# A change to a kernel

A Trainium2 kernel in raw Bass. Each change is traced through the code before it is run; then its result is given, and at the end why.

## The inputs

From the reference program:

~~~python
kernel_name = 'mk_prb_d2_jaxref_r8_79d5a0'
~~~

The reference program's inputs, by name, type and shape:

~~~text
L0_attn_hidden_states: float32 [1, 1024, 512]
L0_attn_Wq: float32 [512, 512]
L0_attn_Wkv: float32 [512, 32]
L0_attn_Wo: float32 [512, 512]
L0_ffn_qweight: int32 [8, 512, 16]
L0_ffn_lut4: float32 [512, 16]
L0_ffn_lut8: float32 [512, 256]
L0_ffn_bias: float32 [512]
L1_attn_wq: float32 [4096, 512]
L1_attn_wk: float32 [1024, 512]
L1_attn_wv: float32 [1024, 512]
L1_attn_wo: float32 [512, 4096]
L1_ffn_gate_w: float32 [1376, 512]
L1_ffn_up_w: float32 [1376, 512]
L1_ffn_down_w: float32 [512, 1376]
L1_ffn_gate_a: float32 [16, 512]
L1_ffn_gate_b: float32 [1376, 16]
L1_ffn_up_a: float32 [16, 512]
L1_ffn_up_b: float32 [1376, 16]
L1_ffn_down_a: float32 [16, 1376]
L1_ffn_down_b: float32 [512, 16]
~~~

## The kernel

This version passes the check below. Parts that the changes do not touch are left out, as marked.

~~~python
from contextlib import ExitStack
import concourse.bass as bass
from concourse import mybir
ALU = mybir.AluOpType
ACT = mybir.ActivationFunctionType
AX = mybir.AxisListType
F32 = mybir.dt.float32
F32R = mybir.dt.float32r
BF16 = mybir.dt.bfloat16
I32 = mybir.dt.int32
P = 128
S, D = 1024, 512
ST, DT, BLK = S // P, D // P, 512
NB = S // BLK
EARLY = 6
EPS = 1e-5
H0, HD0 = 32, 16
# ... lines 18 to 28 stand in the diff
FH, RANK = 1376, 16
FT = -(-FH // P)
FLAST = FH - (FT - 1) * P
RS, RROWS = 32, 96
BEGIN = 2 * P
class Count:
    def __init__(self, sem):
        self.sem, self.n = sem, 0
    def inc(self, ins, by=1):
        ins.then_inc(self.sem, by)
        self.n += by
        return self.n
def products(pe, out, left, right, first, last):
    (lh, ll), (rh, rl) = left, right
    pe.matmul(out, lh, rh, start=first, stop=False)
    pe.matmul(out, lh, rl, start=False, stop=False)
    return pe.matmul(out, ll, rh, start=False, stop=last)
def build(nc, a):
    ctx = ExitStack()
    with ctx:
        def sb(name, shape, dt):
            return ctx.enter_context(nc.sbuf_tensor(name, shape, dt))
        keep = {
            "resid": sb("resid", [P, ST, D], F32),
            "xth": sb("xth", [P, DT, S], F32R),
            "xtl": sb("xtl", [P, DT, S], F32R),
            "identf": sb("identf", [P, P], F32),
# ... lines 56 to 65 left out
class Norm:
    def __init__(self, nc, ctx, keep, name, xn, bank):
        def sb(n, shape, dt=F32):
            return ctx.enter_context(nc.sbuf_tensor(name + n, shape, dt))
        def sem(n):
            return ctx.enter_context(nc.semaphore(name + n))
        self.x, self.xn, self.bank = keep["resid"], xn, bank
        self.xth, self.xtl, self.identf = keep["xth"], keep["xtl"], keep["identf"]
# ... lines 74 to 76 left out
        self.step = sem("norm_step")
        self.veps_ready, self.sd_ready = sem("veps_ready"), sem("sd_ready")
        self.xn_ready, self.turned = sem("xn_ready"), sem("turned")
        self.high_ready, self.low_ready = sem("high_ready"), sem("low_ready")
    def vector(self, nc, dve, arrived, meanwhile=lambda: None):
        step = Count(self.step)
        for st in range(ST):
# ... lines 84 to 86 left out
        for st in range(ST):
# ... lines 88 to 109 left out
        for st in range(ST):
# ... lines 111 to 116 left out
    def tensor(self, nc, pe, tiles):
        for st in tiles:
            pe.wait_ge(self.xn_ready, st + 1)
            for c in range(DT):
                last = nc.tensor.transpose(self.bank(st)[:, c * P:(c + 1) * P], self.xn[:, st, c * P:(c + 1) * P], self.identf[:])
            last.then_inc(self.turned, 1)
# ... lines 123 to 126 left out
        for st in range(ST):
# ... lines 128 to 130 left out
def tri(t):
    return P * t * (t + 1) // 2
# ... lines 133 to 140 left out
def layer0(nc, a, keep):
    ctx = ExitStack()
    with ctx:
        def sb(name, shape, dt=F32):
            return ctx.enter_context(nc.sbuf_tensor(name, shape, dt))
        def sem(name):
            return ctx.enter_context(nc.semaphore(name))
        resid, xth, xtl = keep["resid"], keep["xth"], keep["xtl"]
        identf, identb, masku = keep["identf"], keep["identb"], keep["masku"]
        ps = ctx.enter_context(nc.psum_tensor("ps0", [P, 8, 512], F32))
# ... lines 151 to 158 stand in the diff
        credit = sb("credit", [1, 1])
        qstack = sb("qstack", [P, H0, S], BF16)
        kstack = sb("kstack", [P, tri(ST)], BF16)
        wqh, wql = sb("wqh", [P, DT, D], F32R), sb("wql", [P, DT, D], F32R)
        wlh, wll = wqh, wql
        wl = sb("wl", [P, DT, D])
        vaug = sb("vaug", [P, ST, 32])
        negm = sb("negm", [P, 2, H0])
        mrows = sb("mrows", [H0, 3, P], BF16)
        acc_sb, rden = sb("acc_sb", [P, P]), sb("rden", [P, 4])
        biasb = sb("biasb", [P, D])
        mrest = biasb[0:H0, 0:P]
# ... lines 171 to 178 stand in the diff
            wkv = sbe("wkv", [P, DT, 2 * HD0])
# ... lines 180 to 193 stand in the diff
            rbits = rare.enter_context(nc.sbuf_tensor("rbits", [P, DT * D], I32))
            rhot = rare.enter_context(nc.sbuf_tensor("rhot", [P, D], F32))
            rsum = rare.enter_context(nc.sbuf_tensor("rsum", [P, D], F32))
        x_in = [sem(f"x_in{i}") for i in range(4)]
        const_in, wkv_in, wq_in, wo_in = sem("const_in"), sem("wkv_in"), sem("wq_in"), sem("wo_in")
        aux_in, qw_in, lut_in, bias_in = sem("aux_in"), sem("qw_in"), sem("lut_in"), sem("bias_in")
        esq_ready, mask_ready = sem("esq_ready"), sem("mask_ready")
        wk_high, wk_low, wq_high, wq_low, wo_high, wo_low = (sem(n) for n in ("wk_high", "wk_low", "wq_high", "wq_low", "wo_high", "wo_low"))
        k_ps, v_ps, q_ps = sem("k_ps"), sem("v_ps"), sem("q_ps")
# ... lines 203 to 215 stand in the diff
        any_turned, any_step, flag_ready = sem("any_turned"), sem("any_step"), sem("flag_ready")
        rare_step, rare_w, rare_turned, rare_split, rare_y, rare_used = (
# ... lines 218 to 225 stand in the diff
        def m_bank(t, j):
# ... lines 227 to 244 stand in the diff
        def lead(t):
            return min(t + 1, 3 if t >= LATE else 2)
        def place(t, kt, odd):
            return kt % 4 if t >= LATE else (odd * (t + 1) + kt) % 2
        def distance(t, hg, kt):
            return 2 if t < LATE or (isinstance(hg, int) and hg == 0 and kt < 2) else 4
        def groups(eng, t, step):
            step(t, 0, 0, (t, 1, 1))
            with eng.Fori(0, 2) as pair:
                step(t, pair * 2 + 1, 1, (t, pair * 2 + 2, 0))
                step(t, pair * 2 + 2, 0, (t, pair * 2 + 3, 1))
            for hg in range(5, HG0 - 1):
                step(t, hg, hg % 2, (t, hg + 1, 1 - hg % 2))
            step(t, HG0 - 1, 1, (t + 1, 0, 0) if t + 1 < ST else None)
        MORE = 2
        def maxima_beside(t, hg):
            if isinstance(hg, int) and hg >= HG0 - MORE:
                return (t + 2, hg - (HG0 - MORE)) if t + 2 < ST else None
            return (t + 1, hg + MORE) if t + 1 < ST else None
        def turns_maxima(t, hg):
            return isinstance(hg, int) and hg == HG0 - MORE and t + 1 < ST
        @block.sync
        def _(sp):
            for i in range(4):
                sp.dma_start(resid[:, 2 * i:2 * i + 2, :], a["x"].rearrange("(t p) d -> p t d", p=P)[:, 2 * i:2 * i + 2, :]).then_inc(x_in[i], 16)
            sp.dma_start(identf[:], a["identf"]).then_inc(const_in, 16)
            sp.dma_start(identb[:], a["identb"]).then_inc(const_in, 16)
            sp.dma_start(masku[:], a["masku"]).then_inc(const_in, 16)
# ... lines 273 to 346 stand in the diff
                width = (t + 1) * P
                for c0 in range(0, width, 512):
                    w = min(512, width - c0)
                    diag = c0 + w == width
                    pe.matmul(ps[:, b0 + c0 // 512, 0:w], qstack[0:K_ROWS, h, t * P:(t + 1) * P],
                              kstack[0:K_ROWS, tri(t) + c0:tri(t) + c0 + w], start=True, stop=not diag)
# ... lines 353 to 355 left out
            def m_turn(t):
                pe.wait_ge(m_free, H0 * (t + 1) + MCREDIT)
                if t:
                    pe.wait_ge(m_split, 3 * t)
                    pe.wait_ge(head_done, HG0 * t - MORE)
# ... lines 361 to 414 left out
            def turn(t, hg):
                u = hg + (HG0 * t - 1)
                pe.wait_ge(acc_copied, u + 1)
                if not (isinstance(u, int) and u == 0):
                    pe.wait_ge(head_done, u + 1)
                pe.wait_ge(m_split, 3 * min(t + (2 if isinstance(hg, int) and hg >= HG0 - MORE else 1), ST))
# ... lines 421 to 441 stand in the diff
            last.then_inc(wl_turned, 1)
            def turn_att(t):
                pe.wait_ge(head_done, HG0 * ST + 1)
                if t >= 2:
                    pe.wait_ge(att_low, t - 1)
                for c in range(DT):
                    last = nc.tensor.transpose(ps[:, 6 + t % 2, c * P:(c + 1) * P], xn[:, t, c * P:(c + 1) * P], identf[:])
# ... lines 449 to 468 left out
            with pe.If(some > 0):
# ... lines 470 to 475 left out
                for t in range(ST):
                    if t >= 2:
                        pe.wait_ge(rare_used, 2 * t - 2)
                    for c in range(DT):
                        last = products(pe, ps[:, 6 + t % 2, :], (xth[:, c, t * P:(t + 1) * P], xtl[:, c, t * P:(t + 1) * P]),
# ... lines 481 to 483 left out
        def _(act):
            act.wait_ge(wkv_in, 16)
            nc.scalar.activation(wkh[:, :, 0:AUX].rearrange("p c (r d) -> p c r d", r=7),
                                 wkv[:, :, 0:HD0].unsqueeze(2).to_broadcast([P, DT, 7, HD0]), ACT.Copy).then_inc(wk_high, 1)
            nc.scalar.activation(wkh[:, :, AUX:P], wkv[:, :, HD0:2 * HD0], ACT.Copy).then_inc(wk_high, 1)
# ... lines 489 to 530 stand in the diff
                at = place(t, kt, odd)
                if not (isinstance(n, int) and n < 2):
                    act.wait_ge(av_done, n + 1 - distance(t, hg, kt))
                nc.scalar.activation(pt[:, at, :], ps[:, TB[at], :], ACT.Exp).then_inc(exp_done, 1)
            def unit_group(t, hg, odd, following):
# ... lines 536 to 541 left out
                        exponential(nt, nhg, k, nodd)
                act.wait_ge(av_done, unit(t, hg, t + 1))
                if not (t == 0 and isinstance(hg, int) and hg == 0):
                    act.wait_ge(acc_turned, hg + HG0 * t)
                nc.scalar.activation(acc_sb[:], ps[:, ACCB, 0:P], ACT.Copy).then_inc(acc_copied, 1)
# ... lines 547 to 553 stand in the diff
                if t == 1:
                    act.wait_ge(wo_in, 16)
                    for c in range(DT):
                        nc.scalar.activation(woh[:, c, :], woraw[:, c, :], ACT.Copy).then_inc(wo_high, 1)
            act.wait_ge(wl_turned, 1)
            for c in range(DT):
                nc.scalar.activation(wlh[:, c, :], bank(c), ACT.Copy).then_inc(wl_high, 1)
            for t in range(ST):
# ... lines 562 to 564 left out
                nc.scalar.activation(atth[:, t % 2, :, :], bank(6 + t % 2).rearrange("p (c s) -> p c s", c=DT), ACT.Copy).then_inc(att_high, 1)
        @block.vector
        def _(dve):
# ... lines 568 to 572 left out
            def split_wkv():
                dve.wait_ge(wk_high, 2)
                nc.vector.tensor_tensor(wkl[:, :, 0:AUX].rearrange("p c (r d) -> p c r d", r=7),
                                        wkv[:, :, 0:HD0].unsqueeze(2).to_broadcast([P, DT, 7, HD0]),
                                        wkh[:, :, 0:AUX].bitcast(F32).rearrange("p c (r d) -> p c r d", r=7), ALU.subtract).then_inc(wk_low, 1)
                nc.vector.tensor_tensor(wkl[:, :, AUX:P], wkv[:, :, HD0:2 * HD0], wkh[:, :, AUX:P].bitcast(F32), ALU.subtract).then_inc(wk_low, 1)
            norm.vector(nc, dve, lambda e, st: e.wait_ge(x_in[st // 2], 16), split_wkv)
            def parts(src, scale, n, part0, part1, part2):
                dve.wait_ge(kq_part[0], n + 1)
                if n >= 2:
                    dve.wait_ge(kq_part[2], n - 1)
                nc.vector.scalar_tensor_tensor(out=rest[:, n % 2, :], in0=src, scalar=scale, in1=part0,
                                               op0=ALU.mult, op1=ALU.subtract).then_inc(kq_rest, 1)
# ... lines 586 to 661 stand in the diff
                width = (t + 1) * P
                nc.vector.tensor_reduce(negm[:, t % 2, bass.ds(h, 1)], ps[:, m_bank(t, j):m_bank(t, j) + 4 // m_slots(t), :].rearrange("p b c -> p (b c)")[:, 0:width],
                                        AX.X, ALU.max, negate=True).then_inc(m_free, 1)
            def maxima(t, hg, js=range(4)):
                for j in js:
                    head_max(t, hg * 4 + j, j)
            def split_max(t):
# ... lines 669 to 671 left out
                src = ps[0:H0, TURNB, 0:P]
                nc.vector.tensor_copy(mrows[:, 0, :], src).then_inc(m_split, 1)
                dve.wait_ge(m_split, 3 * t + 1)
                nc.vector.tensor_tensor(mrest, src, mrows[:, 0, :], ALU.subtract).then_inc(any_step, 1)
# ... lines 676 to 679 left out
            def normalise(t, hg):
                u = hg + (HG0 * t - 1)
                dve.wait_ge(acc_turned, u + 1)
                src = ps[:, TURNB, 0:P].rearrange("p (h d) -> p h d", h=4)
                nc.vector.reciprocal(rden[:], src[:, :, HD0]).then_inc(norm_step, 1)
                dve.wait_ge(norm_step, u + 1)
                if isinstance(hg, int) and hg == 0:
                    dst = xn[:, t - 1, (H0 - 4) * HD0:H0 * HD0]
                else:
                    dst = xn[:, t, bass.ds(hg * 64 - 64, 64)]
                nc.vector.tensor_tensor(dst.rearrange("p (h d) -> p h d", h=4), src[:, :, 0:HD0],
                                        rden[:].unsqueeze(2).to_broadcast([P, 4, HD0]), ALU.mult).then_inc(head_done, 1)
            dve.wait_ge(xb_ready, ST)
            with dve.Fori(0, HG0) as hg:
                maxima(0, hg)
# ... lines 695 to 700 stand in the diff
                    maxima(*beside, (0,))
                if turns_maxima(t, hg):
                    split_max(t + 1)
                if beside:
# ... lines 705 to 712 stand in the diff
                with dve.Fori(1, 5) as hg:
                    group(t, hg)
                for hg in range(5, HG0):
                    group(t, hg)
            normalise(ST, 0)
            dve.wait_ge(wl_turned, 1)
            for c in range(DT):
                dve.wait_ge(wl_high, c + 1)
                nc.vector.tensor_tensor(wll[:, c, :], bank(c), wlh[:, c, :].bitcast(F32), ALU.subtract).then_inc(wl_low, 1)
# ... lines 722 to 740 left out
            with dve.If(some > 0):
# ... lines 742 to 769 left out
                for c in range(DT):
                    nc.vector.tensor_copy(wlh[:, c, :], bank(c)).then_inc(rare_split, 1)
                    dve.wait_ge(rare_split, 2 * c + 1)
                    nc.vector.tensor_tensor(wll[:, c, :], bank(c), wlh[:, c, :].bitcast(F32), ALU.subtract).then_inc(rare_split, 1)
                for t in range(ST):
# ... lines 775 to 777 left out
                    nc.vector.tensor_tensor(rsum[:], ps[:, 6 + t % 2, :], xn[:, t, :], ALU.add).then_inc(rare_used, 1)
                    dve.wait_ge(rare_used, 2 * t + 1)
                    dve.wait_ge(x1_ready, ST)
                    nc.vector.copy_predicated(resid[:, t, :], masks[:, t:t + 1].to_broadcast([P, D]), rsum[:]).then_inc(rare_used, 1)
                dve.wait_ge(rare_used, 2 * ST)
                for t in range(ST):
                    next_stats(t)
        @block.gpsimd
# ... lines 786 to 817 stand in the diff
PT_RING, W_RING, RAW_RING = 4, 3, 2
AHEAD = 3
NPAIR, NUNIT, NHEADS = len(PAIRS), len(UNITS), 2 * len(PAIRS)
NCHUNK, NFILL = 2 + G1, NB * (2 + G1)
ROT_STEPS = 4 + 9
NTOK = len(PAIRS) // 2
def group_steps(more):
    turns = [("turn", u) for u in range(NUNIT)]
    main = [[] for _ in PAIRS]
    for u, (j, k) in enumerate(UNITS):
# ... lines 828 to 831 left out
    for j in range(NPAIR):
# ... lines 833 to 841 left out
        if more and j >= NPAIR - 2:
            half = NFILL // 2
# ... lines 844 to 875 left out
def layer1(nc, a, keep):
    ctx = ExitStack()
    with ctx:
        def sb(name, shape, dt=F32):
            return ctx.enter_context(nc.sbuf_tensor(name, shape, dt))
        def sem(name):
            return ctx.enter_context(nc.semaphore(name))
        resid, xth, xtl = keep["resid"], keep["xth"], keep["xtl"]
        identf, identb, masku = keep["identf"], keep["identb"], keep["masku"]
        ps = ctx.enter_context(nc.psum_tensor("ps1", [P, 8, 512], F32))
        def bank(b):
            return ps[:, b % 8, :]
# ... lines 888 to 891 left out
        wh, wl = sb("wh", [P, W_RING, BLK], F32R), sb("wl1", [P, W_RING, BLK], F32R)
        woh, wol = sb("woh1", [P, G1, D], F32R), sb("wol1", [P, G1, D], F32R)
# ... lines 894 to 897 left out
        norm = Norm(nc, ctx, keep, "l1_", None, bank)
        with ExitStack() as early:
            norm.xn = early.enter_context(nc.sbuf_tensor("xn1", [P, ST, D], F32))
        with ExitStack() as late:
            def sbl(name, shape, dt=F32):
                return late.enter_context(nc.sbuf_tensor(name, shape, dt))
# ... lines 904 to 914 left out
        bank_filled, high_ready, low_ready, av_unit = sem("bank_filled"), sem("bk_high"), sem("bk_low"), sem("av_unit")
        o_high, o_low, y_added = sem("o_high"), sem("o_low"), sem("y_added")
        next_in = [sem(f"next_in{i}") for i in range(3)]
        k0_init, waited, low_rank_zero = sem("k0_init"), sem("waited"), sem("low_rank_zero")
# ... lines 919 to 937 left out
        def walk(eng, step, lag=0, late_step=None, before_last=lambda: None):
# ... lines 939 to 965 left out
        def _(sp):
            def load(c, g, k):
                r = k % RAW_RING
                src = a["w1"][g, c] if c < NCHUNK else a["wo1"][g, c - NCHUNK]
# ... lines 970 to 979 left out
            def group(g, chunks):
                for k in range(chunks):
                    sp.wait_ge(w_split, g * CHUNKS + (NCHUNK + k - RAW_RING + 1))
                    if k < G1:
                        load(NCHUNK + k, g, k)
                    else:
                        load(k - G1, g + 1, k)
# ... lines 987 to 1118 left out
        def _(act):
# ... lines 1120 to 1151 left out
            def late_step(s, g):
                kind, n = s
                if kind in ("qk", "qknext"):
# ... lines 1155 to 1158 left out
                    src = qk_banks(n)[:, 0:(t + 1) * P] if t else pbuf(n)
# ... lines 1160 to 1164 left out
        def _(dve):
# ... lines 1166 to 1173 left out
            def rope(f, g):
# ... lines 1175 to 1180 left out
                cols = slice(f % NB * BLK, (f % NB + 1) * BLK)
                src = bank(f % 4)
# ... lines 1183 to 1237 left out
        def _(pool):
# ... lines 1239 to 1243 left out
            def rotated(f, gg):
# ... lines 1245 to 1254 left out
                cols = slice(f % NB * BLK, (f % NB + 1) * BLK)
# ... lines 1256 to 1295 left out
def load_chunk(sp, a, raw, j, par, which, n, arrived):
    k = 3 * par + which
    if which < 2:
        name = "gate" if which == 0 else "up"
        src = a[name + "_last"] if n < P else a[name + "_main"][j]
        sp.dma_start(raw[:, k, 0:DT * n], src).then_inc(arrived, 16)
    else:
        src = a["down_main"][j] if n == P else a["down_last"]
        sp.dma_start(raw[0:n, k, :], src).then_inc(arrived, 16)
def gated(nc, a, keep):
    ctx = ExitStack()
    with ctx:
        def sb(name, shape, dt=F32):
            return ctx.enter_context(nc.sbuf_tensor(name, shape, dt))
        def sem(name):
            return ctx.enter_context(nc.semaphore(name))
        resid, xth, xtl = keep["resid"], keep["xth"], keep["xtl"]
        ps = ctx.enter_context(nc.psum_tensor("ps2", [P, 8, 512], F32))
        raw, low0 = keep["raw"], keep["rot"]
        wh, wl = sb("wh2", [P, 6, BLK], F32R), sb("wl2", [P, 6, BLK], F32R)
        sg, hid = sb("sg", [P, NB, BLK]), sb("hid", [P, NB, BLK])
        hidh, hidl = sb("hidh", [P, 2, S], F32R), sb("hidl", [P, 2, S], F32R)
        araw, identf = keep["araw"], keep["identf"]
# ... lines 1319 to 1325 left out
        waited = sem("waited2")
# ... lines 1327 to 1336 left out
        A_TILES = ((4, 0, 4), (5, 4, 8), (4, 8, 12), (5, 12, 16), (4, 16, 19))
# ... lines 1338 to 1368 left out
        def _(pe):
            pe.sem_inc(down_filled, 1)
            def turn_a(i):
                bank, c0, c1 = A_TILES[i]
# ... lines 1373 to 1451 left out
        def _(act):
            nc.scalar.activation(*spread(0, 2 * DT), ACT.Copy).then_inc(gu_spread, 1)
            def high_a(i):
                bank, c0, c1 = A_TILES[i]
# ... lines 1456 to 1500 left out
        def _(dve):
# ... lines 1502 to 1507 left out
            def split_a(i):
                bank, c0, c1 = A_TILES[i]
                dve.wait_ge(a_high, i + 1)
                part = sta[RS:2 * RS, c0 * P:c1 * P]
# ... lines 1512 to 1514 left out
            def add(j, which):
# ... lines 1516 to 1555 left out
        def _(pool):
# ... lines 1557 to 1566 left out
            def hidden(j):
                n, par = rows(j), j % 2
                for b in range(NB):
                    pool.wait_ge(hid_high, 2 * j + (b + 1))
                    cols = slice(b * BLK, (b + 1) * BLK)
# ... lines 1572 to 1582 left out
def _constants():
    import numpy as np
    bf = mybir.dt.np(BF16)
    def parts(v):
        v = np.asarray(v, np.float32)
        p0 = v.astype(bf)
        p1 = (v - p0.astype(np.float32)).astype(bf)
        return [p0, p1, (v - p0.astype(np.float32) - p1.astype(np.float32)).astype(bf)]
# ... lines 1591 to 1607 left out
    sel = np.zeros((P, 8, 3, AUX), bf)
# ... lines 1609 to 1655 left out
~~~

## The check

Each version is built for the chip and then run in the instruction-level simulator with its race detector on. The run must end, and the outputs must be finite and agree with the reference within bounds. A version can fail by a data race, a semaphore race, a deadlock, NaN or inf, wrong values, a read of memory that it has not written, or a refusal by the build. The simulator fills memory that was never written with NaN and refuses most reads of bytes that still belong to an earlier tile.

## Change 1, to the kernel above

~~~diff
--- before.py
+++ after.py
@@ -18,11 +18,13 @@
 HG0 = H0 // 4
 AUX, K_ROWS, T_ROWS = 112, 121, 124
 QPARTS = (0, 1, 0, 1, 0, 1, 2)
+QT = H0 * HD0 // P
+NQ = QT * NB
+QRING = 4
 KPARTS = (0, 0, 1, 1, 2, 2, 0)
 PT0 = 4
-CODES_AT = (1, 1, 2, 2, 2, 2, 1, 5)
 NPLANE, WORDS, CODES_L, CODES_H = 8, 16, 16, 256
-CUT = D * (D // P) // HG0
+NIBBLES = 8
 EST_T = 64.0
 H1, KV1, HD1 = 32, 8, 128
 G1 = H1 // KV1
@@ -151,8 +153,8 @@
         def bank(b):
             return ps[:, b % 8, :]
         xn = sb("xn0", [P, ST, D])
-        bits = xn[:, 0:DT, :].rearrange("p c n -> p (c n)").bitcast(I32)
         woraw = xn[:, DT:2 * DT, :]
+        bits = woraw.rearrange("p c n -> p (c n)").bitcast(I32)
         norm = Norm(nc, ctx, keep, "l0_", xn, bank)
         esq, enorm, maskf, masks = sb("esq", [P, ST]), sb("enorm", [P, ST]), sb("maskf", [P, 1]), sb("masks", [P, ST], I32)
         flag = sb("flag", [1, 1], I32)
@@ -171,8 +173,8 @@
         qw = sb("qw", [P, NPLANE, DT, WORDS], I32)
         lutl = sb("lutl", [P, DT, CODES_L])
         idx = sb("idx", [P, DT * D], BF16)
-        onehot = sb("onehot", [P, 2, CUT])
-        lut2 = sb("lut2", [P, CODES_L, HG0])
+        onehot = sb("onehot", [P, D])
+        nibble = sb("nibble", [P, 2], I32)
         with ExitStack() as early:
             def sbe(name, shape, dt=F32):
                 return early.enter_context(nc.sbuf_tensor(name, shape, dt))
@@ -180,14 +182,14 @@
             vrows = sbe("vrows", [P, S])
             wkh, wkl = sbe("wkh", [P, DT, P], F32R), sbe("wkl", [P, DT, P], F32R)
             rest = sbe("rest", [P, 2, BLK])
-            parts_sb = [sbe(f"part{i}", [P, 2, S], BF16) for i in range(3)]
-            sel = sbe("sel", [P, 8, 3, AUX], BF16)
+            kparts = [sbe(f"kpart{i}", [P, S], BF16) for i in range(3)]
+            qparts = [sbe(f"qpart{i}", [P, QRING, BLK], BF16) for i in range(3)]
         with ExitStack() as late:
             def sbl(name, shape, dt=F32):
                 return late.enter_context(nc.sbuf_tensor(name, shape, dt))
+            pt = sbl("pt0", [P, PT0, BLK])
             woh, wol = sbl("woh", [P, DT, D], F32R), sbl("wol", [P, DT, D], F32R)
             atth, attl = sbl("atth", [P, 2, DT, P], F32R), sbl("attl", [P, 2, DT, P], F32R)
-            pt = sbl("pt0", [P, PT0, BLK])
         luth = qstack[:, 0:2, :].rearrange("p h s -> p (h s)").bitcast(F32).rearrange("p (c k) -> p c k", c=DT)
         with ExitStack() as rare:
             ridx = rare.enter_context(nc.sbuf_tensor("ridx", [P, DT * D], F32))
@@ -203,13 +205,12 @@
         kq_part = [sem(f"kq_part{i}") for i in range(3)]
         kq_rest = sem("kq_rest")
         v_rows, v_ready, v_init = sem("v_rows"), sem("v_ready"), sem("v_init")
-        sel_in, lut2_made, k_placed = sem("sel_in"), sem("lut2_made"), sem("k_placed")
-        place_filled, placed = sem("place_filled"), [sem("placed_act"), sem("placed_dve")]
+        k_placed, q_placed = sem("k_placed"), [sem(f"q_placed{n}") for n in range(NQ)]
         m_filled, m_free = sem("m_filled"), sem("m_free")
         m_turned, m_split, m_rows = sem("m_turned"), sem("m_split"), sem("m_rows")
         t_filled, exp_done, av_done = sem("t_filled"), sem("exp_done"), sem("av_done")
         acc_copied, acc_turned, norm_step, head_done = (sem(n) for n in ("acc_copied", "acc_turned", "norm_step", "head_done"))
-        bit_step, idx_step, hot_made, wl_step, waited = (sem(n) for n in ("bit_step", "idx_step", "hot_made", "wl_step", "waited0"))
+        bit_step, idx_ready, hot_made, wl_step, waited = (sem(n) for n in ("bit_step", "idx_ready", "hot_made", "wl_step", "waited0"))
         wl_turned, wl_high, wl_low = sem("wl_turned"), sem("wl_high"), sem("wl_low")
         att_turned, att_high, att_low = sem("att_turned"), sem("att_high"), sem("att_low")
         o_ps, y_ps, xb_ready, t_ready, x1_ready = (sem(n) for n in ("o_ps", "y_ps", "xb_ready", "t_ready", "x1_ready"))
@@ -218,8 +219,8 @@
             sem(n) for n in ("rare_step", "rare_w", "rare_turned", "rare_split", "rare_y", "rare_used"))
         luth_in = sem("luth_in")
         block = ctx.enter_context(nc.Block())
-        K_PLACES = 4 + ST - 1
-        QT_PLACES = 8 * NB
+        K_PLACES = 4 * NB + ST - 1
+        Q_PLACED = 16 * len(QPARTS)
         MCREDIT = 4
         def m_slots(t):
             return 4 if (t + 1) * P <= BLK else 2
@@ -227,18 +228,17 @@
             return j % m_slots(t) * (4 // m_slots(t))
         TB = (4, 5, 0, 1)
         ACCB, TURNB = 6, 7
-        def parts_free(eng, n):
-            if n // NB == 1:
-                eng.wait_ge(k_placed, K_PLACES)
-            elif n // NB >= 2:
-                eng.wait_ge(place_filled, QT_PLACES * (n // NB - 1))
+        def k_index(b):
+            return b * (QT + 1)
+        def q_index(n):
+            return n + 1 + n // QT
         def q_bank(n):
             return ps[:, 3 + n % 4, :]
-        def place_bank(i):
-            return ps[0:AUX, (7, 0, 1, 2)[i % 4], :]
-        def all_placed(eng):
-            for sem_placed in placed:
-                eng.wait_ge(sem_placed, QT_PLACES * 4 // 2)
+        def q_slot(part, n):
+            return qparts[part][:, n % QRING, :]
+        def slot_free(eng, n):
+            if n >= QRING:
+                eng.wait_ge(q_placed[n - QRING], Q_PLACED)
         def unit(t, hg, kt):
             return hg * (t + 1) + (HG0 * t * (t + 1) // 2 + kt)
         LATE = ST - 1
@@ -273,74 +273,66 @@
             sp.dma_start(wkv[:], a["wkv0"].rearrange("(c p) n -> p c n", p=P)).then_inc(wkv_in, 16)
             sp.dma_start(wl[:], a["wq0"].rearrange("(c p) n -> p c n", p=P)).then_inc(wq_in, 16)
             sp.dma_start(qw[:], a["qw"].rearrange("l (c p) w -> p l c w", p=P)).then_inc(qw_in, 16)
-            sp.dma_start(lutl[:], a["lut4"].rearrange("(c p) k -> p c k", p=P)).then_inc(lut_in, 16)
-            sp.dma_start(sel[:], a["sel"]).then_inc(sel_in, 16)
+            sp.dma_start(biasb[:], a["bias"].partition_broadcast(P)).then_inc(bias_in, 16)
             sp.dma_start(qstack[AUX:K_ROWS, :, :], a["qaux"]).then_inc(aux_in, 16)
             sp.dma_start(kstack[AUX:T_ROWS, :], a["kaux"]).then_inc(aux_in, 16)
-            sp.dma_start(biasb[:], a["bias"].partition_broadcast(P)).then_inc(bias_in, 16)
-            sp.wait_ge(norm.turned, ST)
-            sp.wait_ge(esq_ready, ST)
-            sp.dma_start(woraw, a["wo0"].rearrange("(c p) n -> p c n", p=P)).then_inc(wo_in, 16)
+            sp.dma_start(lutl[:], a["lut4"].rearrange("(c p) k -> p c k", p=P)).then_inc(lut_in, 16)
+            for n in range(NQ):
+                qt, b = n % QT, n // QT
+                for part in range(3):
+                    sp.wait_ge(kq_part[part], q_index(n) + 1)
+                    for r, taken in enumerate(QPARTS):
+                        if taken == part:
+                            sp.dma_start(qstack[HD0 * r:HD0 * (r + 1), 8 * qt:8 * qt + 8, b * BLK:(b + 1) * BLK],
+                                         q_slot(part, n)).then_inc(q_placed[n], 16)
+            def load_wo():
+                sp.wait_ge(idx_ready, 1)
+                sp.dma_start(woraw, a["wo0"].rearrange("(c p) n -> p c n", p=P)).then_inc(wo_in, 16)
             for t in range(ST):
                 sp.wait_ge(m_split, 3 * t + 3)
                 if t:
                     sp.wait_ge(m_rows, 48 * t)
                 for i in range(3):
                     sp.dma_start(qstack[K_ROWS + i:K_ROWS + i + 1, :, t * P:(t + 1) * P], mrows[:, i, :]).then_inc(m_rows, 16)
+                if t == 0:
+                    load_wo()
             sp.wait_ge(head_done, HG0 * ST + 1)
             sp.dma_start(luth, a["lut8"].rearrange("(c p) k -> p c k", p=P)).then_inc(luth_in, 16)
             sp.wait_ge(luth_in, 16)
         @block.tensor
         def _(pe):
             pe.wait_ge(const_in, 48)
-            norm.tensor(nc, pe, range(ST))
-            pe.wait_ge(wk_low, 2)
-            for b in range(NB):
+            norm.tensor(nc, pe, range(EARLY))
+            def project_k(b):
                 pe.wait_ge(norm.low_ready, ST // NB * (b + 1))
                 for c in range(DT):
                     last = products(pe, bank(b), (wkh[:, c, :], wkl[:, c, :]),
                                     (xth[:, c, b * BLK:(b + 1) * BLK], xtl[:, c, b * BLK:(b + 1) * BLK]), c == 0, c == DT - 1)
                 last.then_inc(k_ps, 1)
+            def project_q(n):
+                qt, b = n % QT, n // QT
+                if n < 4:
+                    pe.wait_ge(norm.low_ready, 4 + n)
+                else:
+                    pe.wait_ge(kq_rest, q_index(n - 4) + 1)
+                for c in range(DT):
+                    last = products(pe, q_bank(n), (wqh[:, c, qt * P:(qt + 1) * P], wql[:, c, qt * P:(qt + 1) * P]),
+                                    (xth[:, c, b * BLK:(b + 1) * BLK], xtl[:, c, b * BLK:(b + 1) * BLK]), c == 0, c == DT - 1)
+                last.then_inc(q_ps, 1)
+            pe.wait_ge(wk_low, 2)
+            project_k(0)
             pe.wait_ge(wq_low, DT)
-            def project_q(qt):
-                for n in (NB * qt, NB * qt + 1):
-                    b = n % NB
-                    if n >= 4:
-                        pe.wait_ge(kq_rest, NB + n - 3)
-                    for c in range(DT):
-                        last = products(pe, q_bank(n), (wqh[:, c, qt * P:(qt + 1) * P], wql[:, c, qt * P:(qt + 1) * P]),
-                                        (xth[:, c, b * BLK:(b + 1) * BLK], xtl[:, c, b * BLK:(b + 1) * BLK]), c == 0, c == DT - 1)
-                    last.then_inc(q_ps, 1)
-            def place_q(qt):
-                for i in range(3):
-                    pe.wait_ge(kq_part[i], NB + NB * (qt + 1))
-                for h in range(8):
-                    for b in range(NB):
-                        i = QT_PLACES * qt + NB * h + b
-                        if i == 1:
-                            pe.wait_ge(kq_rest, NB)
-                            pe.wait_ge(v_rows, NB)
-                        if i == 3:
-                            pe.wait_ge(v_ready, 1)
-                        if i >= 4:
-                            pe.wait_ge(placed[b], (i - 4) // NB + 1)
-                        for part in range(3):
-                            last = pe.matmul(place_bank(i), sel[:, h, part, :], parts_sb[part][:, (qt + 1) % 2, b * BLK:(b + 1) * BLK],
-                                             start=part == 0, stop=part == 2)
-                        last.then_inc(place_filled, 1)
             project_q(0)
+            norm.tensor(nc, pe, range(EARLY, ST))
+            for n in range(1, QT):
+                project_q(n)
+            project_k(1)
             for st in range(ST):
                 pe.wait_ge(v_rows, st // (ST // NB) + 1)
                 last = nc.tensor.transpose(ps[:, 2, st * 32:(st + 1) * 32], vrows[96:128, st * P:(st + 1) * P], identf[96:128, 96:128])
             last.then_inc(v_ps, 1)
-            pe.wait_ge(sel_in, 16)
-            for qt in range(4):
-                if qt < 3:
-                    project_q(qt + 1)
-                place_q(qt)
-            pe.wait_ge(mask_ready, 1)
-            pe.wait_ge(kq_rest, NB + 4 * NB)
-            nc.tensor.transpose(ps[0:1, 4, 0:P], maskf[:], identf[:]).then_inc(any_turned, 1)
+            for n in range(QT, NQ):
+                project_q(n)
             def m_scores(t, h, j):
                 pe.wait_ge(m_free, h + (t * H0 + MCREDIT + 1 - m_slots(t)))
                 b0 = m_bank(t, j)
@@ -421,21 +413,28 @@
                 nc.tensor.transpose(ps[:, TURNB, 0:P], acc_sb[:], identf[:]).then_inc(acc_turned, 1)
             pe.wait_ge(aux_in, 32)
             pe.wait_ge(k_placed, K_PLACES)
-            all_placed(pe)
-            with pe.Fori(0, HG0) as hg:
+            pe.wait_ge(kq_rest, NB + NQ)
+            pe.wait_ge(v_ready, 1)
+            for hg in range(HG0):
+                if hg % 2 == 0:
+                    pe.wait_ge(q_placed[hg // 2], Q_PLACED)
                 for j in range(4):
                     m_scores(0, hg * 4 + j, j)
             m_turn(0)
             for h in range(4 * MORE):
                 m_scores(1, h, h % 4)
-            pe.wait_ge(v_ready, 1)
+            pe.wait_ge(mask_ready, 1)
+            nc.tensor.transpose(ps[0:1, 4, 0:P], maskf[:], identf[:]).then_inc(any_turned, 1)
             pe.wait_ge(flag_ready, 1)
             pe.wait_ge(m_rows, 48)
             t_scores(0, 0, 0, 0)
             for t in range(ST):
+                if t == 1:
+                    for n in range(QT, NQ):
+                        pe.wait_ge(q_placed[n], Q_PLACED)
                 groups(pe, t, unit_group)
             turn(ST, 0)
-            pe.wait_ge(wl_step, 1 + CODES_L * HG0)
+            pe.wait_ge(wl_step, 1 + CODES_L * DT)
             for ot in range(DT):
                 for c in range(DT):
                     last = nc.tensor.transpose(ps[:, c, ot * P:(ot + 1) * P], wl[:, ot, c * P:(c + 1) * P], identf[:])
@@ -489,42 +488,39 @@
             norm.scalar_sqrt(nc, act)
             act.wait_ge(wq_in, 16)
             for c in range(DT):
-                nc.scalar.activation(wqh[:, c, :], wl[:, c, :], ACT.Copy).then_inc(wq_high, 1)
+                nc.scalar.activation(wqh[:, c, :].rearrange("p (q d h) -> p q d h", q=QT, d=HD0),
+                                     wl[:, c, :].rearrange("p (q h d) -> p q d h", q=QT, d=HD0), ACT.Copy).then_inc(wq_high, 1)
             norm.scalar_high(nc, act)
+            def two_parts(src, scale, n, out0, out1):
+                nc.scalar.activation(out0, src, ACT.Copy, scale=scale).then_inc(kq_part[0], 1)
+                act.wait_ge(kq_rest, n + 1)
+                nc.scalar.activation(out1, rest[:, n % 2, :], ACT.Copy).then_inc(kq_part[1], 1)
+            def k_parts(b):
+                act.wait_ge(k_ps, b + 1)
+                cols = slice(b * BLK, (b + 1) * BLK)
+                nc.scalar.activation(vrows[96:128, cols], ps[96:128, b, :], ACT.Copy).then_inc(v_rows, 1)
+                two_parts(bank(b), 1.0, k_index(b), kparts[0][:, cols], kparts[1][:, cols])
+            def q_two_parts(n):
+                act.wait_ge(q_ps, n + 1)
+                slot_free(act, n)
+                two_parts(q_bank(n), HD0 ** -0.5, q_index(n), q_slot(0, n), q_slot(1, n))
+            k_parts(0)
+            for n in range(QT):
+                q_two_parts(n)
+            k_parts(1)
             for st in range(ST):
                 act.wait_ge(norm.xn_ready, st + 1)
                 if st:
                     act.wait_ge(esq_ready, st)
-                nc.scalar.activation(rest[:, 0, :], xn[:, st, :], ACT.Square, accum_out=esq[:, st:st + 1]).then_inc(esq_ready, 1)
+                nc.scalar.activation(onehot[:], xn[:, st, :], ACT.Square, accum_out=esq[:, st:st + 1]).then_inc(esq_ready, 1)
             act.wait_ge(esq_ready, ST)
             nc.scalar.activation(enorm[:], esq[:], ACT.Sqrt).then_inc(esq_ready, 1)
-            def two_parts(src, scale, n, out0, out1):
-                nc.scalar.activation(out0, src, ACT.Copy, scale=scale).then_inc(kq_part[0], 1)
-                act.wait_ge(kq_rest, n + 1)
-                nc.scalar.activation(out1, rest[:, n % 2, :], ACT.Copy).then_inc(kq_part[1], 1)
-            for b in range(NB):
-                act.wait_ge(k_ps, b + 1)
-                cols = slice(b * BLK, (b + 1) * BLK)
-                nc.scalar.activation(vrows[96:128, cols], ps[96:128, b, :], ACT.Copy).then_inc(v_rows, 1)
-                two_parts(bank(b), 1.0, b, parts_sb[0][:, 0, cols], parts_sb[1][:, 0, cols])
-            def q_parts(qt):
-                for n in (NB * qt, NB * qt + 1):
-                    act.wait_ge(q_ps, n + 1)
-                    cols = slice(n % NB * BLK, (n % NB + 1) * BLK)
-                    parts_free(act, n)
-                    two_parts(q_bank(n), HD0 ** -0.5, NB + n, parts_sb[0][:, (qt + 1) % 2, cols], parts_sb[1][:, (qt + 1) % 2, cols])
-            q_parts(0)
             act.wait_ge(v_ps, 1)
             act.wait_ge(v_init, 2)
             nc.scalar.activation(vaug[:, :, 0:HD0], ps[:, 2, 0:ST * 32].rearrange("p (t d) -> p t d", t=ST)[:, :, HD0:32],
                                  ACT.Copy).then_inc(v_ready, 1)
-            for qt in range(4):
-                if qt < 3:
-                    q_parts(qt + 1)
-                for h in range(8):
-                    i = QT_PLACES * qt + NB * h
-                    act.wait_ge(place_filled, i + 1)
-                    nc.scalar.activation(qstack[0:AUX, 8 * qt + h, 0:BLK], place_bank(i), ACT.Copy).then_inc(placed[0], 1)
+            for n in range(QT, NQ):
+                q_two_parts(n)
             def exponential(t, hg, kt, odd):
                 n = unit(t, hg, kt)
                 act.wait_ge(t_filled, n + 1)
@@ -547,7 +543,6 @@
                 if following:
                     for k in range(before, lead(nt)):
                         exponential(nt, nhg, k, nodd)
-            all_placed(act)
             exponential(0, 0, 0, 0)
             for t in range(ST):
                 groups(act, t, unit_group)
@@ -586,76 +581,77 @@
                 dve.wait_ge(kq_rest, n + 1)
                 dve.wait_ge(kq_part[1], n + 1)
                 nc.vector.tensor_tensor(part2, rest[:, n % 2, :], part1, ALU.subtract).then_inc(kq_part[2], 1)
-            def take_bits(level, js):
-                for j in js:
-                    nc.vector.tensor_scalar(bits[:, j:DT * D:32], qw[:, level, :, :].rearrange("p c w -> p (c w)"),
-                                            j, 1, ALU.logical_shift_right, ALU.bitwise_and).then_inc(bit_step, 1)
-            def add_plane(level):
-                dve.wait_ge(bit_step, 32 * (level + 1))
-                if level == 0:
-                    nc.vector.tensor_copy(idx[:], bits).then_inc(idx_step, 1)
-                else:
-                    nc.vector.scalar_tensor_tensor(out=idx[:], in0=bits, scalar=float(1 << level),
-                                                   in1=idx[:], op0=ALU.mult, op1=ALU.add).then_inc(idx_step, 1)
-                dve.wait_ge(idx_step, level + 1)
-            dve.wait_ge(qw_in, 16)
-            dve.wait_ge(norm.turned, ST)
-            dve.wait_ge(esq_ready, ST)
-            take_bits(0, range(32))
-            add_plane(0)
-            for b in range(NB):
+            nc.vector.memset(nibble[:, 0:1], 0x1111).then_inc(bit_step, 1)
+            dve.wait_ge(bit_step, 1)
+            nc.vector.tensor_scalar(nibble[:, 1:2], nibble[:, 0:1], 16, None, ALU.logical_shift_left).then_inc(bit_step, 1)
+            dve.wait_ge(bit_step, 2)
+            nc.vector.tensor_tensor(nibble[:, 0:1], nibble[:, 0:1], nibble[:, 1:2], ALU.bitwise_or).then_inc(bit_step, 1)
+            def k_parts(b):
                 dve.wait_ge(k_ps, b + 1)
                 cols = slice(b * BLK, (b + 1) * BLK)
-                parts(bank(b), 1.0, b, *(part[:, 0, cols] for part in parts_sb))
-            for i in range(3):
-                dve.wait_ge(kq_part[i], NB)
-            whole = tri(ST - 1)
-            for lo, hi in ((0, 32), (32, 64), (64, 96), (96, AUX)):
-                part = KPARTS[lo // HD0]
-                nc.vector.tensor_copy(kstack[lo:hi, whole:whole + S], parts_sb[part][lo:hi, 0, :]).then_inc(k_placed, 1)
-            dve.wait_ge(k_placed, 4)
-            for t in range(ST - 1):
-                nc.vector.tensor_copy(kstack[0:AUX, tri(t):tri(t + 1)], kstack[0:AUX, whole:whole + (t + 1) * P]).then_inc(k_placed, 1)
-            def q_parts(qt):
-                for n in (NB * qt, NB * qt + 1):
-                    dve.wait_ge(q_ps, n + 1)
-                    cols = slice(n % NB * BLK, (n % NB + 1) * BLK)
-                    parts_free(dve, n)
-                    parts(q_bank(n), HD0 ** -0.5, NB + n, *(part[:, (qt + 1) % 2, cols] for part in parts_sb))
-            q_parts(0)
-            for qt in range(4):
-                if qt < 3:
-                    q_parts(qt + 1)
-                for h in range(8):
-                    i = QT_PLACES * qt + NB * h + 1
-                    dve.wait_ge(place_filled, i + 1)
-                    nc.vector.tensor_copy(qstack[0:AUX, 8 * qt + h, BLK:S], place_bank(i)).then_inc(placed[1], 1)
-                    if qt < 3:
-                        take_bits(qt + 1, range(4 * h, 4 * h + 4))
-                if qt < 3:
-                    add_plane(qt + 1)
-            dve.wait_ge(lut_in, 16)
-            for half in range(2):
-                nc.vector.tensor_copy(lut2[:].rearrange("p c (o i) -> p c o i", i=2)[:, :, :, half], lutl[:].rearrange("p o c -> p c o")).then_inc(lut2_made, 1)
-            dve.wait_ge(lut2_made, 2)
-            def codes(t, hg):
-                n = CODES_AT[t]
-                for i in range(n):
-                    k = hg * n + (HG0 * sum(CODES_AT[:t]) + i)
-                    if not (isinstance(k, int) and k == i):
-                        dve.wait_ge(wl_step, k + (1 if i == 0 else 0))
-                    c = sum(CODES_AT[:t]) + i
-                    part = slice(hg * CUT, (hg + 1) * CUT) if isinstance(hg, int) else bass.ds(hg * CUT, CUT)
-                    entry = slice(hg, hg + 1) if isinstance(hg, int) else bass.ds(hg, 1)
-                    nc.vector.tensor_scalar(onehot[:, i % 2, :], idx[:, part], float(c), lut2[:, c, entry],
-                                            ALU.is_equal, ALU.mult).then_inc(hot_made, 1)
+                n = k_index(b)
+                parts(bank(b), 1.0, n, *(part[:, cols] for part in kparts))
+                for i in range(3):
+                    dve.wait_ge(kq_part[i], n + 1)
+                whole = tri(ST - 1)
+                for lo, hi in ((0, 32), (32, 64), (64, 96), (96, AUX)):
+                    part = KPARTS[lo // HD0]
+                    nc.vector.tensor_copy(kstack[lo:hi, whole + b * BLK:whole + (b + 1) * BLK], kparts[part][lo:hi, cols]).then_inc(k_placed, 1)
+                dve.wait_ge(k_placed, 8 * b + 4)
+                for t in range(4 * b, min(4 * b + 4, ST - 1)):
+                    nc.vector.tensor_copy(kstack[0:AUX, tri(t):tri(t + 1)], kstack[0:AUX, whole:whole + (t + 1) * P]).then_inc(k_placed, 1)
+            def q_parts(n):
+                dve.wait_ge(q_ps, n + 1)
+                slot_free(dve, n)
+                parts(q_bank(n), HD0 ** -0.5, q_index(n), *(q_slot(part, n) for part in range(3)))
+            k_parts(0)
+            for n in range(QT):
+                q_parts(n)
+            k_parts(1)
+            for n in range(QT, NQ):
+                q_parts(n)
+            shifted = bits[:, 0:16 * DT * WORDS].rearrange("p (l k w) -> p l k w", l=4, k=4)
+            taken = bits[:, 16 * DT * WORDS:32 * DT * WORDS].rearrange("p (w j) -> p w j", j=16)
+            bit_count = Count(bit_step)
+            bit_count.n = 3
+            def bit_op(ins):
+                dve.wait_ge(bit_step, bit_count.inc(ins))
+            def shift_planes():
+                dve.wait_ge(qw_in, 16)
+                dve.wait_ge(norm.turned, ST)
+                dve.wait_ge(esq_ready, ST)
+                planes = qw[:, 0:4, :, :].rearrange("p l c w -> p l (c w)")
+                for k in range(4):
+                    bit_op(nc.vector.tensor_scalar(shifted[:, :, k, :], planes, k, None, ALU.logical_shift_right))
+            def mask_planes():
+                flat = bits[:, 0:16 * DT * WORDS]
+                bit_op(nc.vector.tensor_tensor(flat, flat, nibble[:, 0:1].to_broadcast([P, 16 * DT * WORDS]), ALU.bitwise_and))
+            def join_planes():
+                for level in range(1, 4):
+                    bit_op(nc.vector.tensor_scalar(shifted[:, level, :, :], shifted[:, level, :, :], level, None, ALU.logical_shift_left))
+                bit_op(nc.vector.tensor_tensor(shifted[:, 0:2, :, :], shifted[:, 0:2, :, :], shifted[:, 2:4, :, :], ALU.bitwise_or))
+                bit_op(nc.vector.tensor_tensor(shifted[:, 0, :, :], shifted[:, 0, :, :], shifted[:, 1, :, :], ALU.bitwise_or))
+            def take_codes(half):
+                for i in range(4):
+                    bit_op(nc.vector.tensor_scalar(taken[:, :, 4 * i:4 * i + 4].rearrange("p w k -> p k w"), shifted[:, 0, :, :],
+                                                   4 * (4 * half + i), 15, ALU.logical_shift_right, ALU.bitwise_and))
+                bit_op(nc.vector.tensor_copy(idx[:].rearrange("p (w j) -> p w j", j=32)[:, :, 16 * half:16 * half + 16], taken))
+            def code_steps(hg):
+                if hg == 1:
+                    shift_planes()
+                elif hg == 2:
+                    mask_planes()
+                elif hg == 3:
+                    join_planes()
+                elif hg in (4, 5):
+                    take_codes(hg - 4)
+                    if hg == 5:
+                        dve.sem_inc(idx_ready, 1)
             dve.wait_ge(esq_ready, ST + 1)
             astep = Count(any_step)
             astep.inc(nc.vector.tensor_scalar(masks[:], enorm[:], EST_T, None, ALU.is_gt))
             dve.wait_ge(any_step, 1)
             nc.vector.tensor_reduce(maskf[:], masks[:], AX.X, ALU.max).then_inc(mask_ready, 1)
-            dve.wait_ge(any_turned, 1)
-            nc.vector.tensor_reduce(flag[:], ps[0:1, 4, 0:P], AX.X, ALU.max).then_inc(flag_ready, 1)
             def head_max(t, h, j):
                 n = h + t * H0
                 dve.wait_ge(m_filled, n + 1)
@@ -695,6 +691,8 @@
             split_max(0)
             for hg in range(MORE):
                 maxima(1, hg)
+            dve.wait_ge(any_turned, 1)
+            nc.vector.tensor_reduce(flag[:], ps[0:1, 4, 0:P], AX.X, ALU.max).then_inc(flag_ready, 1)
             def group(t, hg):
                 beside = maxima_beside(t, hg)
                 if beside:
@@ -705,8 +703,10 @@
                     maxima(*beside, (1, 2, 3))
                 if t or not (isinstance(hg, int) and hg == 0):
                     normalise(t, hg)
-                codes(t, hg)
-            for t in range(ST):
+            for hg in range(HG0):
+                group(0, hg)
+                code_steps(hg)
+            for t in range(1, ST):
                 if t == DT:
                     dve.wait_ge(wo_low, DT)
                 group(t, 0)
@@ -786,32 +786,32 @@
         def _(pool):
             for c in range(DT):
                 pool.wait_ge(wq_high, c + 1)
-                nc.gpsimd.tensor_tensor(wql[:, c, :], wl[:, c, :], wqh[:, c, :].bitcast(F32), ALU.subtract).then_inc(wq_low, 1)
+                nc.gpsimd.tensor_tensor(wql[:, c, :].rearrange("p (q d h) -> p q d h", q=QT, d=HD0),
+                                        wl[:, c, :].rearrange("p (q h d) -> p q d h", q=QT, d=HD0),
+                                        wqh[:, c, :].bitcast(F32).rearrange("p (q d h) -> p q d h", q=QT, d=HD0), ALU.subtract).then_inc(wq_low, 1)
             pool.wait_ge(wq_low, DT)
             nc.gpsimd.memset(wl[:], 0.0).then_inc(wl_step, 1)
             pool.wait_ge(bias_in, 16)
             for st in range(ST):
                 pool.wait_ge(norm.xn_ready, st + 1)
                 nc.gpsimd.tensor_tensor(resid[:, st, :], resid[:, st, :], biasb[:], ALU.add).then_inc(xb_ready, 1)
-            def codes(t, hg):
-                n = CODES_AT[t]
-                for i in range(n):
-                    k = hg * n + (HG0 * sum(CODES_AT[:t]) + i)
-                    pool.wait_ge(hot_made, k + 1)
-                    pool.wait_ge(wl_step, k + 1)
-                    pool.sem_inc(waited, 1)
-                    part = slice(hg * CUT, (hg + 1) * CUT) if isinstance(hg, int) else bass.ds(hg * CUT, CUT)
-                    flat = wl[:].rearrange("p c n -> p (c n)")
-                    nc.gpsimd.tensor_tensor(flat[:, part], flat[:, part], onehot[:, i % 2, :], ALU.add).then_inc(wl_step, 1)
-            for t in range(ST):
-                if CODES_AT[t]:
-                    codes(t, 0)
-                    with pool.Fori(1, HG0) as hg:
-                        codes(t, hg)
-                if t == 2:
-                    for c in range(DT):
-                        pool.wait_ge(wo_high, c + 1)
-                        nc.gpsimd.tensor_tensor(wol[:, c, :], woraw[:, c, :], woh[:, c, :].bitcast(F32), ALU.subtract).then_inc(wo_low, 1)
+            def codes(c0, c1):
+                for c in range(c0, c1):
+                    for ot in range(DT):
+                        k = DT * c + ot
+                        pool.wait_ge(wl_step, k + 1)
+                        nc.gpsimd.tensor_scalar(onehot[:], idx[:, ot * D:(ot + 1) * D], float(c), lutl[:, ot, c:c + 1],
+                                                ALU.is_equal, ALU.mult).then_inc(hot_made, 1)
+                        pool.wait_ge(hot_made, k + 1)
+                        nc.gpsimd.tensor_tensor(wl[:, ot, :], wl[:, ot, :], onehot[:], ALU.add).then_inc(wl_step, 1)
+            pool.wait_ge(lut_in, 16)
+            pool.wait_ge(esq_ready, ST)
+            pool.wait_ge(idx_ready, 1)
+            codes(0, CODES_L // 2)
+            for c in range(DT):
+                pool.wait_ge(wo_high, c + 1)
+                nc.gpsimd.tensor_tensor(wol[:, c, :], woraw[:, c, :], woh[:, c, :].bitcast(F32), ALU.subtract).then_inc(wo_low, 1)
+            codes(CODES_L // 2, CODES_L)
 QUADS = ((7, 0), (5, 2), (6, 1), (4, 3))
 PAIRS = [(t, p) for a, b in QUADS for t, p in ((a, 0), (b, 0), (a, 1), (b, 1))]
 UNITS = [(j, k) for j, (t, _) in enumerate(PAIRS) for k in range(0, t + 1, 2)]
~~~

### Trace

**Step 1. Hunks in order.**
- Constants: `QT`=4, `NQ`=8, `QRING`=4; `CODES_AT` and `CUT` go.
- `bits` moves to xn tiles 4..7, the same bytes as `woraw`.
- `onehot` becomes [P,512], `lut2` goes, `nibble` is new.
- Early pool: `kparts`, `qparts` replace `parts_sb`, `sel`; `pt` moves to the front of the late pool.
- Semaphores: `q_placed[0..7]` and `idx_ready` in; `placed`, `place_filled`, `sel_in`, `lut2_made`, `idx_step` out. Indices `k_index`, `q_index`, `slot_free`.
- SP: q rows go by DMA into `qstack`; `woraw` loads later.
- PE: norm split at 6, new projection order, flag transpose (bank 4 as before) moved to after `m_scores(1)`.
- ACT, DVE, Pool: permuted wq, new part order, nibble decoding, one-hot on Pool.

**Step 2. Space.** Shared: `onehot` stays 2 KiB, `lut2` gives back 512 bytes, `nibble` takes 8. Early pool: wkv 512 + vrows 4096 + wkh/wkl 4096 + rest 4096 + kparts 6144 + qparts 12288 = 31232 bytes. Late pool: pt 8192 + woh/wol 16384 + atth/attl 8192 = 32768. Late still sets the maximum and the shared part shrinks, so space does not grow.

**Step 3. Part counters.** ACT and DVE run k0, q0..q3, k1, q4..q7. `k_index` gives 0 and 5; `q_index` gives 1,2,3,4,6,7,8,9. Each matches its ordinal. In `parts`, n=9 reuses `rest[:,1]` after `kq_part[2]` ≥ 8, which item 7 raises after `kq_part[1]` ≥ 8, so ACT has read it. PE's `kq_rest` ≥ `NB + NQ` = 10 is the full total.

**Step 4. The q ring.** For n=4 both engines wait `q_placed[0]` ≥ 16·7 = 112. SP issues exactly seven DMAs for n=0, all on that semaphore, after all three parts reached 2. The full count is waited, which is what the Trainium skill on DMA requires before a DMA's data counts as landed. The slot's ACT and DVE users finished before `kq_part[2]`, so reuse is safe. n=7 waits `q_placed[3]` likewise.

**Step 5. Does the q DMA move the right elements?** The source is [128,512], the destination [16,8,512] with partition in dim 0 and head and column inside a partition. `wqh` columns are q·128 + d·8 + h, from `"p (q h d) -> p q d h"`, so source row 8d+h lands at partition 16r+d, head 8qt+h. Part `QPARTS[r]` meets `KPARTS[r]`. Counts are 65536 on both sides. The kept `mrows` DMA already pairs [1,32,128] with [32,128], though it differs only by a unit dim; a builder shape check is a small residual risk. Pool's `wql` uses the same views, three free dims as in `split_wkv`.

**Step 6. PSUM banks in projection.** Norm transposes use banks 0..7 by st. `project_k(0)` uses bank 0 after `low_ready` ≥ 4. q0 uses bank 3 after 4; q1 bank 4 after 5; q2 bank 5 after 6; q3 bank 6 after 7; k1 bank 1 after 8. Each wait covers the tile held there. v uses bank 2, later than 8. q4 returns to bank 3 after `kq_rest` ≥ 2, meaning q0 has been read by ACT and DVE. b=1 columns of `xth` are covered by k1's wait.

**Step 7. Can this order stall?** PE reaches q0 needing `wq_low`, from Pool after ACT's `wq_high`, which precede `scalar_high`. Tiles 6 and 7 transpose after q0 without needing DVE's `k_parts`. The v transposes need `v_rows` ≥ 2, from ACT's `k_parts(1)`, preceded by k0 and by q0..q3, whose slots start free. ACT then waits `v_ps`, and PE is not waiting on ACT there. The chain advances.

**Step 8. kstack.** b=0: four copies, wait 4, then t=0..3, total 8. b=1: four more, wait 12, then t=4,5,6, total 15. `K_PLACES` = 8+7 = 15. t=3 reads 512 columns, exactly block 0; t=4 reads 640 after both blocks.

**Step 9. Maxima and first scores.** Banks 0..3 previously held k0, k1, v and q0/q4. PE waits `kq_rest` 10 and `v_ready` 1, clearing all four. For t=0, hg=0,2,4,6 waits `q_placed[0..3]`. t=0 work reaches only t=1 and t=2, block 0. Before t=1's groups PE waits q_placed 4..7; block 1 first appears through (4, ..) at t=2. No early read.

**Step 10. Flag moved: a cycle?** `m_scores(1,7)` needs `m_free` ≥ 7+33 = 40, that is credit 4 plus 36 maxima. DVE does all of `maxima(1,0..1)` before waiting `any_turned`, so PE gets there. `mask_ready` was raised before the maxima. Bank 4 held q1/q5, read by then; `t_scores` writes bank 4 only after `flag_ready`.

**Step 11. Early and late overlays.** `pt` slots 0 and 1, bytes 0..4095, cover wkv and most of vrows. vrows is last read by the v transposes, earlier on PE, and `v_ready` follows. ACT's first exponential waits `t_filled`, later on PE. `woh`, bytes 8192..16383, covers the end of wkl, rest and part of kparts; wol and atth/attl cover the rest of kparts and qparts. ACT writes `woh` after t=1's `av_done`, and PE passed `q_placed[7]` before that, hence part 2 of q7 and its DMAs are done. `wol` comes after `wo_high`. This is why `pt` had to move, and the move is sufficient. Rare buffers now overlie pt, woh and wol; the omitted waits there are not printed.

**Step 12. The bits region.** `shifted` takes ints 0..1023 and `taken` 1024..2047. `normalise` writes xn tiles 0..2 while t is under 3, and tile 4 only after DVE waits `wo_low` at t=4. Shifting waits `turned` and `esq_ready` 8. `load_wo` waits `idx_ready`, raised at hg=5 after `bit_op` waited for the last copy; a sequencer increment is sound there. SP blocked on it has already issued t=0's `m_rows`, and t=1's `m_split` comes at hg=6, after. No loop.

**Step 13. Decoding by hand.** nibble: 0x1111, then 0x11110000, OR gives 0x11111111; three increments, `bit_count.n = 3`. After shift k and mask, bit 4i is plane bit 4i+k. Planes shift left by level and OR together, so nibble i of `shifted[0,k,w]` is the code for j=4i+k. Half 1, i=3 shifts by 28 and masks 15, so sign fill is harmless. idx lands at w·32+j, the old placement. Bitwise steps are raw-bit exact per the Trainium skill's scalar-operand page, and each in-place step is waited.

**Step 14. Pool codes.** k=0 waits `wl_step` 1 (the memset); the add then waits `hot_made` 1, raised by the one-hot, and raises `wl_step` to 2; k=1 waits 2. End value 65 = `1 + CODES_L * DT`. These waits supply what the Trainium skill's GPSIMD page asks between Pool instructions. ACT's Square scratch in `onehot` ends before `esq_ready` 8, which Pool waits. `lutl` is covered by `lut_in`. `wo_low` needs nothing from later DVE work.

**Step 15. Weighing.** No fault was found. Omitted lines could still name a removed buffer, and the reshaping DMA is the newest build-time form. The riskiest access is the overlay of late buffers on `qparts`, closed by `pe.wait_ge(q_placed[n], Q_PLACED)` at t=1. The forecast is that the version passes.

Verdict before the run: it passes the check (chance of passing: 79 in 100).

### Result

The version passed the check. It also gave the right result on a Trainium2 chip.

## Why change 1 passed

A near version failed with a data race:

~~~text
RaceCondition: Single-core race (core 0)
WRITE(xn0) without proper synchronization with prior op WRITE(xn0) which is DVE instruction #138, but this WRITE is only synchronized with DVE instructions through #137.
Prior Instruction I-6226 : DVE TensorTensor wait:S[norm_step]>=1 out=[dt.float32@xn0_set:[[4096, 128], [1, 64]]] in=[dt.float32@ps0_set+3584:[[4096, 128], [32, 4], [1, 16]], dt.float32@rden_set:[[4, 128], [1, 4], [0, 16]]] op=AluOpType.mult  update:S[head_done]++1
[cut]
~~~

From that version to this one:

~~~diff
--- before.py
+++ after.py
@@ -154,6 +154,6 @@
             return ps[:, b % 8, :]
         xn = sb("xn0", [P, ST, D])
-        bits = xn[:, 0:DT, :].rearrange("p c n -> p (c n)").bitcast(I32)
         woraw = xn[:, DT:2 * DT, :]
+        bits = woraw.rearrange("p c n -> p (c n)").bitcast(I32)
         norm = Norm(nc, ctx, keep, "l0_", xn, bank)
         esq, enorm, maskf, masks = sb("esq", [P, ST]), sb("enorm", [P, ST]), sb("maskf", [P, 1]), sb("masks", [P, ST], I32)
@@ -286,7 +286,7 @@
                             sp.dma_start(qstack[HD0 * r:HD0 * (r + 1), 8 * qt:8 * qt + 8, b * BLK:(b + 1) * BLK],
                                          q_slot(part, n)).then_inc(q_placed[n], 16)
-            sp.wait_ge(norm.turned, ST)
-            sp.wait_ge(esq_ready, ST)
-            sp.dma_start(woraw, a["wo0"].rearrange("(c p) n -> p c n", p=P)).then_inc(wo_in, 16)
+            def load_wo():
+                sp.wait_ge(idx_ready, 1)
+                sp.dma_start(woraw, a["wo0"].rearrange("(c p) n -> p c n", p=P)).then_inc(wo_in, 16)
             for t in range(ST):
                 sp.wait_ge(m_split, 3 * t + 3)
@@ -295,4 +295,6 @@
                 for i in range(3):
                     sp.dma_start(qstack[K_ROWS + i:K_ROWS + i + 1, :, t * P:(t + 1) * P], mrows[:, i, :]).then_inc(m_rows, 16)
+                if t == 0:
+                    load_wo()
             sp.wait_ge(head_done, HG0 * ST + 1)
             sp.dma_start(luth, a["lut8"].rearrange("(c p) k -> p c k", p=P)).then_inc(luth_in, 16)
@@ -618,4 +620,5 @@
                 dve.wait_ge(qw_in, 16)
                 dve.wait_ge(norm.turned, ST)
+                dve.wait_ge(esq_ready, ST)
                 planes = qw[:, 0:4, :, :].rearrange("p l c w -> p l (c w)")
                 for k in range(4):
~~~

The riskiest place is the scratch `bits`, because it lies in `xn`, which also receives the attention output. In the t=0 loop, `group(0, hg)` runs `normalise`, and `code_steps(hg)` then writes `bits`. At hg=1, `normalise` writes `xn[:, 0, 0:64]`, and `shift_planes` follows on the same engine.

The near version had `bits = xn[:, 0:DT, :]`, which is tiles 0 to 3. The message names the earlier writer: the DVE TensorTensor that waits `norm_step` >= 1 and writes 64 columns at the start of `xn0`, which is `normalise(0, 1)`. The later write is not printed; likely it is the first shift, ordered only through #137. Ordering alone would still put codes over finished head outputs (not run).

This version takes `bits` from `woraw`, tiles 4 to 7. `normalise` first reaches tile 4 at t=4, after `dve.wait_ge(wo_low, DT)`. The move needs a second line: `load_wo` waits `idx_ready`, raised after the last waited copy out of `bits`, so the load of `wo0` cannot overwrite codes in use. It is called at t == 0, after the first `m_rows` transfers that the scores need.

The rule follows from this reading of the message: two writes to the same bytes that are both on VectorE need a wait or an explicit drain between them. The Trainium skill on VectorE likewise says its automatic DRAIN after every op is no data fence.

The trace in hindsight. The forecast was right. Step 12 decided it: it placed `shifted` and `taken` in tiles 4 to 7, set them against the tiles `normalise` writes, and closed the reload with `idx_ready`. Step 4 is wrong in one detail without effect: SP issues each part's transfers once that part's own count in `kq_part` is reached, not after all three parts reached 2; the full wait of 112 on `q_placed` still covers all seven. The totals of 31232 and 32768 bytes, `K_PLACES` 15, the wait of 40 on `m_free` and the final `wl_step` of 65 all recount. The result settles step 5's doubt whether the build accepts the reshaping DMA, and step 15's doubt about a removed buffer still being named. Step 11 left the rare-path waits open because those lines are not printed.

To carry over. When scratch is aliased onto a tensor that later receives results, list which slices the result writes reach while the scratch is live, and check that the load sharing those bytes waits for the last scratch read.
